# Two-layer network: polynomial approximator with sparse LoRA experts, then selective scan

A Trainium2 kernel in raw Bass, and a series of changes to it. Each change is traced through the code, then its result is given.

The kernel walks 1024 tokens in `NB` = 4 blocks of 256. `PROLOGUE` prepares block 0, and each `BODY` pass runs the layer-1 scan and output of one block while it computes layer 0 and the scan's inputs for the next; `LAST` finishes block 3. The sync engine streams weight chunks through the four-slot `ring` and through the pairs `down_sb` and `gate_sb`. The tensor engine accumulates in PSUM, and the vector, scalar and gpsimd engines work on SBUF tiles that are reused by index, such as `gcl[:, i % 2, :]` and `gg[:, i % 3, :]`. Every engine follows the same step lists, and counting semaphores whose thresholds are computed from the block index `c` and the step index `i` order reads and writes.

## The inputs

The reference program's inputs, by name, type and shape:

~~~text
L0_attn_hidden_states: float32 [1, 1024, 512]
L0_attn_up_w: float32 [128, 512]
L0_attn_gate_w: float32 [128, 512]
L0_attn_local_point: float32 [128]
L0_attn_local_approx_output: float32 [512, 128]
L0_attn_fuse_weight: float32 [512, 128, 6]
L0_attn_discount_factor: float32 [6]
L0_attn_ffn_gate_w: float32 [1248, 512]
L0_attn_ffn_up_w: float32 [1248, 512]
L0_attn_ffn_down_w: float32 [512, 1248]
L0_ffn_W_base: float32 [512, 512]
L0_ffn_b_base: float32 [512]
L0_ffn_W_router: float32 [8, 512]
L0_ffn_b_router: float32 [8]
L0_ffn_lora_A: float32 [8, 512, 16]
L0_ffn_lora_B: float32 [8, 16, 512]
L1_attn_W_in: float32 [2048, 512]
L1_attn_conv_w: float32 [1024, 4]
L1_attn_conv_b: float32 [1024]
L1_attn_W_x: float32 [64, 1024]
L1_attn_W_dt: float32 [1024, 32]
L1_attn_b_dt: float32 [1024]
L1_attn_A_log: float32 [1024, 16]
L1_attn_D: float32 [1024]
L1_attn_W_out: float32 [512, 1024]
L1_ffn_w: float32 [512, 512]
L1_ffn_b: float32 [512]
L1_ffn_lora_a: float32 [512, 16]
L1_ffn_lora_b: float32 [16, 512]
~~~

## The kernel

This version passes the check below.

~~~python
from contextlib import ExitStack
import concourse.bass as bass
from concourse import mybir
F32 = mybir.dt.float32
ALU = mybir.AluOpType
ACT = mybir.ActivationFunctionType
AX_X = mybir.AxisListType.X
P = 128
T = 1024
TB = 256
NB = T // TB
TC = TB // P
H = 512
KH = H // P
F = 1280
NF = F // P
G = 6
MIN_ORDER = 4
THD = 2.5
E, R0 = 8, 16
DI = 1024
NJ = DI // P
NS = 16
NH = NS // 2
NK = 2 * NJ
KC = 4
RT = 32
RX = 16
LORA_SCALE = 2.0
A_LOG_MAX = 80.0
SP_OPS = 10
FLOOR = -40.0
CW = 1024
UPG, BASE, GU, WXP, F1, WO, WX = 0, 1, 3, 13, 14, 16, 20
NCHUNK = 24
RING = 4
C_LORA_A, C_LORA_B, C_LAO, C_FUSE = 0, 512, 1024, 1536
C_ROUTER = C_FUSE + G * H
C_ALOG = C_ROUTER + KH * E
C_LA1 = C_ALOG + NJ * NS
C_VEC = C_LA1 + KH * RX
V_LP, V_B0, V_CW, V_CB, V_BDT, V_D, V_B1 = 0, 1, 5, 37, 45, 53, 61
V_DISC, V_BR = 65, 71
NRES = C_VEC + V_BR + E
K_ID, K_MEAN, K_RMS, K_INV, K_EPS = 0, 128, 256, 384, 392
NCONST = 394
def scan_order():
    slots = []
    for k in range(NK):
        j, early, late = k // 2, [], []
        early.append(("add0", k))
        if k % 2 == 0 and j + 1 < NJ:
            early.append(("dg_a", j + 1))
        if k + 1 < NK:
            early += [("exp", k + 1), ("mul", k + 1)]
        early += [("scan", k), ("cmul", k)]
        if k % 2 == 0 and j + 1 < NJ:
            late += [("dg_b", j + 1), ("dg_c", j + 1)]
        if k >= 2:
            late.append(("red", k - 2))
            if k % 2:
                late.append(("fin", (k - 3) // 2))
        slots.append((early, late))
    slots.append(([("red", NK - 2), ("red", NK - 1), ("fin", NJ - 1)], []))
    return slots
def layer0_order():
    out = [("mean0", 0, 4), ("var0", 0, 4), ("router", 0, 4), ("updelta", 0, 8), ("lora", 0, 4), ("power", 0, 0),
           ("experts", 0, 2), ("gu", 0, 8), ("base", 0, 16), ("gu", 1, 8), ("hmul", 0, 0)]
    for f in range(NF):
        out.append(("down", f, 4))
        if f + 2 < NF:
            out.append(("gu", f + 2, 8))
        if f + 1 < NF:
            out.append(("hmul", f + 1, 0))
    out += [("taylor", 0, 28), ("loraout", 0, 4), ("x1", 0, 0)]
    return out
def phase_a(with_layer0):
    slots, rest = scan_order(), layer0_order() if with_layer0 else []
    total, done, out = sum(w for _, _, w in rest) or 1, 0, []
    for k, (early, late) in enumerate(slots):
        out += early
        while rest and (done < total * (k + 1) / NK or k >= NK - 1):
            s, i, w = rest.pop(0)
            done += w
            out.append(("next", s, i))
        out += late
    return out
def pre_order():
    out = []
    for c in range(4):
        out.append(("winx", c))
        if c:
            out.append(("conv", c - 1))
        if c > 1:
            out.append(("csilu", c - 2))
    out += [("conv", 3), ("csilu", 2), ("csilu", 3), ("wx", 0), ("rms", 0), ("dg_a", 0)]
    out += [("bc", i) for i in range(4)] + [("dg_b", 0), ("dg_c", 0)] + [("bc", i) for i in range(4, 8)]
    out += [("keepx", 0)]
    out += [("exp", 0), ("mul", 0)] + [("bc", i) for i in range(8, 16)]
    return out
PROLOGUE = ([("next", s, i) for s, i, _ in layer0_order()] + [("next", "mean1", 0), ("next", "var1", 0)]
            + [("next",) + s for s in pre_order()])
OUT_STEPS = [("ffn1a", 0), ("ffn1", 0), ("next", "mean1", 0), ("wout", 0), ("wout", 1), ("next", "var1", 0),
             ("wout", 2), ("wout", 3), ("out", 0)]
BODY = ([("next", "xload", 0)] + phase_a(True) + OUT_STEPS + [("next",) + s for s in pre_order()] + [("store", 0)])
LAST = phase_a(False) + [s for s in OUT_STEPS if s[0] != "next"] + [("store", 0)]
def streamed(order):
    out = []
    for s in order:
        nxt = s[0] == "next"
        s, i = (s[1:] if nxt else s)[:2]
        if s in ("updelta", "wx"):
            out.append(({"updelta": UPG, "wx": WXP}[s], 0, nxt))
        elif s in ("base", "ffn1"):
            out += [({"base": BASE, "ffn1": F1}[s], kk, nxt) for kk in range(2)]
        elif s in ("gu", "wout", "winx"):
            out.append(({"gu": GU, "wout": WO, "winx": WX}[s], i, nxt))
        elif s in ("down", "dg_a"):
            out.append((s, i, nxt))
    return out
def in_ring(order):
    return [c for c in streamed(order) if c[0] not in ("down", "dg_a")]
def run(eng, step):
    def stretch(order, first, b, turns):
        n = first
        for s in order:
            nxt = s[0] == "next"
            step(s[-2], s[-1], b + 1 if nxt else b, (n, turns))
            n += len(in_ring([s]))
    stretch(PROLOGUE, 0, -1, 0)
    with eng.Fori(0, NB - 1) as b:
        stretch(BODY, N0, b, b)
    stretch(LAST, N0 + N1 * (NB - 1), NB - 1, 0)
N0, N1 = len(in_ring(PROLOGUE)), len(in_ring(BODY))
assert N1 % RING == 0
def bc_rows(i):
    part, r = i // 4, 2 * (i % 4)
    return (part // 2) * NH + r, part % 2
def after(eng, sem, n):
    if not isinstance(n, int) or n > 0:
        eng.wait_ge(sem, n)
def build(nc, xT, chunks, down_w, gate_w, res, wdt, lb1, consts, outT):
    with ExitStack() as ctx:
        def sb(name, shape):
            return ctx.enter_context(nc.sbuf_tensor(name, shape, F32))
        def bank(name, shape=(P, 2, TB)):
            return ctx.enter_context(nc.psum_tensor(name, list(shape), F32))
        def sem(name):
            return ctx.enter_context(nc.semaphore(name))
        ring = sb("ring", [P, RING, CW])
        resw = sb("resw", [P, NRES])
        down_sb = sb("down_sb", [P, 2, H])
        gate_sb = sb("gate_sb", [P, 2, H])
        wdt_sb = sb("wdt_sb", [RT, DI])
        lb1_sb = sb("lb1_sb", [RX, H])
        cst = sb("cst", [P, NCONST])
        negA = sb("negA", [P, NJ, NS])
        cm = sb("cm", [P, G])
        nlp = sb("nlp", [P, 1])
        ones8 = sb("ones8", [P, E])
        cum = sb("cum", [P, TC, E])
        x_sb = sb("x_sb", [P, KH, TB])
        xn0 = sb("xn0", [P, KH, TB])
        sq = sb("sq", [P, KH, TB])
        rstd = sb("rstd", [P, TB])
        up = sb("up", [P, TB])
        delta = sb("delta", [P, TB])
        keep = sb("keep", [P, TB])
        q = sb("q", [P, G, TB])
        z8 = sb("z8", [P, TC, E])
        zs = sb("zs", [P, TC, E])
        tau = sb("tau", [P, TC])
        wrep = sb("wrep", [P, TC, P])
        hw = sb("hw", [P, TB])
        gcl = sb("gcl", [P, 2, TB])
        sig = sb("sig", [P, 2, TB])
        h = sb("h", [P, 3, TB])
        xres = sb("xres", [P, KH, TB])
        xn1 = sb("xn1", [P, KH, TB])
        xpad = sb("xpad", [P, NJ, TB + KC - 1])
        u = sb("u", [P, NJ, TB])
        bct = sb("bct", [P, TB])
        Bb = sb("Bb", [P, NS, TB])
        Cb = sb("Cb", [P, NS, TB])
        xb = sb("xb", [P, TB])
        ee = sb("ee", [P, TB])
        ww = sb("ww", [P, TB])
        gs = sb("gs", [P, TB])
        gg = sb("gg", [P, 3, TB])
        dt = sb("dt", [P, 2, TB])
        du = sb("du", [P, 2, TB])
        e0 = sb("e0", [P, 2, NS])
        c0 = sb("c0", [P, 2, NH])
        hprev = sb("hprev", [P, NJ, NS])
        dA = sb("dA", [P, 2, NH, TB])
        bs = sb("bs", [P, 4, NH, TB])
        fa = sb("fa", [P, TB])
        ha = sb("ha", [RX, TB])
        cv, cs = q[:, 0:4, :], sig
        ssm, rr = h[:, 0, :], h[:, 1, :]
        def vec(i, rows=P):
            return resw[0:rows, C_VEC + i:C_VEC + i + 1]
        ident = cst[:, K_ID:K_ID + P]
        mean_w = cst[:, K_MEAN:K_MEAN + P]
        rms_w = cst[:, K_RMS:K_RMS + P]
        inv_k = cst[:, K_INV:K_INV + E]
        lora_a = resw[:, C_LORA_A:C_LORA_A + KH * P].rearrange("p (k m) -> p k m", k=KH)
        lora_b = resw[:, C_LORA_B:C_LORA_B + H]
        lao = resw[:, C_LAO:C_LAO + H]
        fuse = resw[:, C_FUSE:C_FUSE + G * H].rearrange("p (g m) -> p g m", g=G)
        router = resw[:, C_ROUTER:C_ROUTER + KH * E].rearrange("p (k m) -> p k m", k=KH)
        a_log = resw[:, C_ALOG:C_ALOG + NJ * NS]
        la1 = resw[:, C_LA1:C_LA1 + KH * RX].rearrange("p (k m) -> p k m", k=KH)
        disc = resw[:, C_VEC + V_DISC:C_VEC + V_DISC + G]
        b_router = resw[:, C_VEC + V_BR:C_VEC + V_BR + E]
        pair = [bank("pair0"), bank("pair1")]
        acc = [bank("acc0"), bank("acc1")]
        ybank = bank("ybank")
        small = bank("small")
        side = [bank("side0"), bank("side1")]
        s_res, s_setup_act, s_setup_dve = sem("s_res"), sem("s_setup_act"), sem("s_setup_dve")
        s_chunk = [sem(f"s_chunk{i}") for i in range(RING)]
        s_downw = [sem("s_downw0"), sem("s_downw1")]
        s_gatew = [sem("s_gatew0"), sem("s_gatew1")]
        s_basew, s_f1w, s_wo = sem("s_basew"), sem("s_f1w"), sem("s_wo")
        s_x = sem("s_x")
        s_mean = [sem("s_mean0"), sem("s_mean1")]
        s_xc = [sem("s_xc0"), sem("s_xc1")]
        s_sq = [sem("s_sq0"), sem("s_sq1")]
        s_var = [sem("s_var0"), sem("s_var1")]
        s_rstd = [sem("s_rstd0"), sem("s_rstd1")]
        s_xn = [sem("s_xn0"), sem("s_xn1")]
        s_router, s_sparse = sem("s_router"), sem("s_sparse")
        s_ud, s_uds, s_pow, s_tay = sem("s_ud"), sem("s_uds"), sem("s_pow"), sem("s_tay")
        s_lora, s_wt, s_hw = sem("s_lora"), sem("s_wt"), sem("s_hw")
        s_gu, s_gcl, s_sig, s_silu, s_h, s_down = (sem("s_gu"), sem("s_gcl"), sem("s_sig"), sem("s_silu"),
                                                  sem("s_h"), sem("s_down"))
        s_acc0, s_x1, s_keepx = sem("s_acc0"), sem("s_x1"), sem("s_keepx")
        s_winx, s_xpad, s_conv, s_csig, s_u, s_halo = (sem("s_winx"), sem("s_xpad"), sem("s_conv"), sem("s_csig"),
                                                       sem("s_u"), sem("s_halo"))
        s_ssm, s_ssq, s_rms, s_rr, s_bct = sem("s_ssm"), sem("s_ssq"), sem("s_rms"), sem("s_rr"), sem("s_bct")
        s_bc, s_bce = sem("s_bc"), sem("s_bce")
        s_dg, s_xb, s_gcg, s_e, s_w, s_ln, s_m = (sem("s_dg"), sem("s_xb"), sem("s_gcg"), sem("s_e"), sem("s_w"),
                                                  sem("s_ln"), sem("s_m"))
        s_dt, s_du, s_gsig, s_gg = sem("s_dt"), sem("s_du"), sem("s_gsig"), sem("s_gg")
        s_e0, s_exp, s_c0, s_mul, s_add0, s_scan, s_hprev, s_cmul, s_red, s_fa, s_z = (
            sem("s_e0"), sem("s_exp"), sem("s_c0"), sem("s_mul"), sem("s_add0"), sem("s_scan"), sem("s_hprev"),
            sem("s_cmul"), sem("s_red"), sem("s_fa"), sem("s_z"))
        s_ffn1a, s_ha, s_ffn1, s_acc1, s_out, s_store = (sem("s_ffn1a"), sem("s_ha"), sem("s_ffn1"), sem("s_acc1"),
                                                         sem("s_out"), sem("s_store"))
        NRESDMA = 4
        block = ctx.enter_context(nc.Block())
        @block.sync
        def _(sp):
            def ring_used(kind, i, c):
                sem_, n = {UPG: (s_ud, c + 1), BASE: (s_basew, 2 * c + i + 1), GU: (s_gu, NF * c + i + 1),
                           WXP: (s_ssm, c + 1), F1: (s_f1w, 2 * c + i + 1), WO: (s_wo, 4 * c + i + 1),
                           WX: (s_winx, 4 * c + i + 1)}[kind]
                sp.wait_ge(sem_, n)
            def load(order, first, b, before):
                ahead = list(before)
                for kind, i, nxt in streamed(order):
                    c = b + 1 if nxt else b
                    if kind == "down":
                        after(sp, s_down, NF * c + i - 1)
                        sp.dma_start(down_sb[:, i % 2, :], down_w[i]).then_inc(s_downw[i % 2], 16)
                    elif kind == "dg_a":
                        after(sp, s_dg, NJ * c + i - 1)
                        sp.dma_start(gate_sb[:, i % 2, :], gate_w[i]).then_inc(s_gatew[i % 2], 16)
                    else:
                        if len(ahead) >= RING:
                            ring_used(*ahead[-RING])
                        slot = first % RING
                        sp.dma_start(ring[:, slot, :], chunks[kind + i]).then_inc(s_chunk[slot], 16)
                        ahead.append((kind, i, c))
                        first += 1
            def tail(order, b):
                return [(kind, i, b + 1 if nxt else b) for kind, i, nxt in in_ring(order)][-RING:]
            sp.dma_start(x_sb[:, :, :], xT[:, :, 0:TB]).then_inc(s_x, 16)
            sp.dma_start(cst[:, :], consts).then_inc(s_res, 16)
            sp.dma_start(resw[:, :], res).then_inc(s_res, 16)
            sp.dma_start(wdt_sb[:, :], wdt).then_inc(s_res, 16)
            sp.dma_start(lb1_sb[:, :], lb1).then_inc(s_res, 16)
            load(PROLOGUE, 0, -1, [])
            with sp.Fori(0, NB - 1) as b:
                load(BODY, N0, b, tail(BODY, b - 1))
            load(LAST, N0 + N1 * (NB - 1), NB - 1, tail(BODY, NB - 2))
            sp.wait_ge(s_store, 16 * NB)
        @block.tensor
        def _(pe):
            pe.wait_ge(s_res, 16 * NRESDMA)
            def chunk(n, more=0):
                at = n[0] + more
                pe.wait_ge(s_chunk[at % RING], 16 * (at // RING + 1) + 16 * (N1 // RING) * n[1])
                return ring[:, at % RING, :]
            def mm(out, w, x, start, stop):
                return nc.tensor.matmul(out, w, x, start=start, stop=stop, skip_group_check=True)
            def norm_sum(l, c, out, src):
                for k in range(KH):
                    m = mm(out, mean_w, src[:, k, :], k == 0, k == KH - 1)
                return m
            def step(s, i, c, t):
                if s in ("mean0", "mean1"):
                    l = int(s[-1])
                    src = x_sb
                    if l == 0:
                        pe.wait_ge(s_x, 16 * c + 16)
                        after(pe, s_bct, c)
                    else:
                        pe.wait_ge(s_x1, KH * c + KH)
                        after(pe, s_ha, c)
                    norm_sum(l, c, small[:, 0, :], src).then_inc(s_mean[l], 1)
                elif s in ("var0", "var1"):
                    l = int(s[-1])
                    pe.wait_ge(s_sq[l], c + 1)
                    norm_sum(l, c, small[:, 1, :], sq).then_inc(s_var[l], 1)
                elif s == "router":
                    pe.wait_ge(s_xn[0], c + 1)
                    for tc in range(TC):
                        for k in range(KH):
                            m = mm(small[:, 0, tc * E:(tc + 1) * E], xn0[:, k, tc * P:(tc + 1) * P],
                                   router[:, k, :], k == 0, k == KH - 1)
                    m.then_inc(s_router, 1)
                elif s == "updelta":
                    after(pe, s_bce, NK * c)
                    w = chunk(t).rearrange("p (k m) -> p k m", k=KH)
                    for half in range(2):
                        for k in range(KH):
                            m = mm(pair[0][:, half, :], w[:, k, half * P:(half + 1) * P], xn0[:, k, :],
                                   k == 0, k == KH - 1)
                    m.then_inc(s_ud, 1)
                elif s == "lora":
                    for k in range(KH):
                        m = mm(pair[1][:, 1, :], lora_a[:, k, :], xn0[:, k, :], k == 0, k == KH - 1)
                elif s == "experts":
                    pe.wait_ge(s_sparse, SP_OPS * c + SP_OPS)
                    for tc in range(TC):
                        m = nc.tensor.matmul(pair[1][:, 0, tc * P:(tc + 1) * P], wrep[:, tc, :], ident,
                                             start=True, stop=True, is_transpose=True, skip_group_check=True)
                    m.then_inc(s_lora, 1)
                elif s == "gu":
                    if i == 0:
                        pe.wait_ge(s_uds, 3 * c + 3)
                    elif i == 1:
                        pe.wait_ge(s_hw, c + 1)
                    else:
                        pe.wait_ge(s_h, NF * c + i - 1)
                    w = chunk(t).rearrange("p (k m) -> p k m", k=KH)
                    for half in range(2):
                        for k in range(KH):
                            m = mm(pair[i % 2][:, half, :], w[:, k, half * P:(half + 1) * P], xn0[:, k, :],
                                   k == 0, k == KH - 1)
                    m.then_inc(s_gu, 1)
                elif s == "base":
                    after(pe, s_out, KH * c - KH)
                    for kk in range(2):
                        w = chunk(t, kk).rearrange("p (k m) -> p k m", k=2)
                        for k in range(2):
                            for mt in range(KH):
                                m = mm(acc[mt // 2][:, mt % 2, :], w[:, k, mt * P:(mt + 1) * P],
                                       xn0[:, 2 * kk + k, :], kk == 0 and k == 0 and mt % 2 == 0, False)
                        m.then_inc(s_basew, 1)
                elif s == "down":
                    pe.wait_ge(s_h, NF * c + i + 1)
                    pe.wait_ge(s_downw[i % 2], 16 * (NF // 2) * c + 16 * (i // 2 + 1))
                    for mt in range(KH):
                        m = mm(acc[mt // 2][:, mt % 2, :], down_sb[:, i % 2, mt * P:(mt + 1) * P], h[:, i % 3, :],
                               False, False)
                    m.then_inc(s_down, 1)
                elif s == "taylor":
                    for mt in range(KH):
                        m = mm(acc[mt // 2][:, mt % 2, :], lao[:, mt * P:(mt + 1) * P], up[:, :], False, False)
                    pe.wait_ge(s_tay, 4 * c + 4)
                    pe.wait_ge(s_pow, 9 * c + 9)
                    for g in range(G):
                        for mt in range(KH):
                            m = mm(acc[mt // 2][:, mt % 2, :], fuse[:, g, mt * P:(mt + 1) * P], q[:, g, :],
                                   False, False)
                elif s == "loraout":
                    pe.wait_ge(s_hw, c + 1)
                    for mt in range(KH):
                        m = mm(acc[mt // 2][:, mt % 2, :], lora_b[:, mt * P:(mt + 1) * P], hw[:, :],
                               False, True)
                    m.then_inc(s_acc0, 1)
                elif s == "winx":
                    pe.wait_ge(s_xn[1], c + 1)
                    if i >= 2:
                        pe.wait_ge(s_xpad, 4 * c + i - 1)
                    else:
                        after(pe, s_gcg, NJ * c)
                    w = chunk(t).rearrange("p (k m) -> p k m", k=KH)
                    for half in range(2):
                        for k in range(KH):
                            m = mm(side[i % 2][:, half, :], w[:, k, half * P:(half + 1) * P], xn1[:, k, :],
                                   k == 0, k == KH - 1)
                    m.then_inc(s_winx, 1)
                elif s == "wx":
                    w_x = chunk(t).rearrange("p (k m) -> p k m", k=NJ)
                    for k in range(NJ):
                        pe.wait_ge(s_u, NJ * c + k + 1)
                        m = mm(small[:, 0, :], w_x[:, k, :], u[:, k, :], k == 0, k == NJ - 1)
                    m.then_inc(s_ssm, 1)
                elif s == "rms":
                    pe.wait_ge(s_ssq, 2 * c + 2)
                    mm(small[:, 1, :], rms_w, sq[:, 0, :], True, True).then_inc(s_rms, 1)
                elif s == "bc":
                    if i < 2:
                        pe.wait_ge(s_h, NF * c + NF)
                        pe.wait_ge(s_bct, c + 1)
                    else:
                        pe.wait_ge(s_bce, NK * c + i - 1)
                    for half in range(2):
                        n, which = bc_rows(i)
                        row = RT + NS * which + n + half
                        m = mm(pair[i % 2][:, half, :], cst[:, K_ID + row:K_ID + row + 1].to_broadcast([P, P]),
                               bct[:, :], True, True)
                    m.then_inc(s_bc, 1)
                elif s == "dg_a":
                    pe.wait_ge(s_bct, c + 1)
                    if i < 2:
                        pe.wait_ge(s_xpad, 4 * c + 4)
                    else:
                        pe.wait_ge(s_gcg, NJ * c + i - 1)
                        pe.wait_ge(s_xb, NJ * c + i - 1)
                    mm(side[i % 2][:, 0, :], wdt_sb[:, i * P:(i + 1) * P], bct[0:RT, :], True, True)
                    pe.wait_ge(s_gatew[i % 2], 16 * (NJ // 2) * c + 16 * (i // 2 + 1))
                    for k in range(KH):
                        m = mm(side[i % 2][:, 1, :], gate_sb[:, i % 2, k * P:(k + 1) * P], xn1[:, k, :],
                               k == 0, k == KH - 1)
                    m.then_inc(s_dg, 1)
                elif s == "red":
                    j, hn = i // 2, i % 2
                    pe.wait_ge(s_cmul, NK * c + i + 1)
                    if hn == 0:
                        after(pe, s_fa, NJ * c + j)
                    for n in range(NH):
                        m = mm(ybank[:, 0, :], ident, bs[:, i % 4, n, :], hn == 0 and n == 0,
                               hn == 1 and n == NH - 1)
                    m.then_inc(s_red, 1)
                elif s == "ffn1a":
                    for k in range(KH):
                        m = mm(small[0:RX, 0, :], la1[:, k, :], xn1[:, k, :], k == 0, k == KH - 1)
                    m.then_inc(s_ffn1a, 1)
                elif s == "ffn1":
                    if isinstance(c, int):
                        pe.wait_ge(s_out, KH * c)
                    else:
                        pe.wait_ge(s_x1, KH * c + 2 * KH)
                    for kk in range(2):
                        w = chunk(t, kk).rearrange("p (k m) -> p k m", k=2)
                        for k in range(2):
                            for mt in range(KH):
                                m = mm(acc[mt // 2][:, mt % 2, :], w[:, k, mt * P:(mt + 1) * P],
                                       xn1[:, 2 * kk + k, :], kk == 0 and k == 0 and mt % 2 == 0, False)
                        m.then_inc(s_f1w, 1)
                    pe.wait_ge(s_ha, c + 1)
                    for mt in range(KH):
                        m = mm(acc[mt // 2][:, mt % 2, :], lb1_sb[:, mt * P:(mt + 1) * P], ha[:, :], False, False)
                    m.then_inc(s_ffn1, 1)
                elif s == "wout":
                    pe.wait_ge(s_z, NJ * c + 2 * i + 2)
                    w = chunk(t).rearrange("p (k m) -> p k m", k=2)
                    for k in range(2):
                        for mt in range(KH):
                            m = mm(acc[mt // 2][:, mt % 2, :], w[:, k, mt * P:(mt + 1) * P], u[:, 2 * i + k, :],
                                   False, i == 3 and k == 1)
                    m.then_inc(s_wo, 1)
            run(pe, step)
        @block.vector
        def _(dve):
            V = nc.vector
            V.memset(hprev[:, :, :], 0.0).then_inc(s_setup_dve, 1)
            V.memset(dA[:, :, :, 0:1], 0.0).then_inc(s_setup_dve, 1)
            V.memset(ones8[:, :], 1.0).then_inc(s_setup_dve, 1)
            V.memset(xpad[:, :, 0:KC - 1], 0.0).then_inc(s_halo, 1)
            dve.wait_ge(s_res, 16 * NRESDMA)
            V.tensor_scalar(negA[:, :, :].rearrange("p j n -> p (j n)"), a_log, A_LOG_MAX, None,
                            ALU.min).then_inc(s_setup_dve, 1)
            V.tensor_scalar(nlp[:, :], vec(V_LP), -1.0, None, ALU.mult).then_inc(s_setup_dve, 1)
            dve.wait_ge(s_setup_act, 2)
            V.tensor_scalar(negA[:, :, :], negA[:, :, :], -1.0, None, ALU.mult).then_inc(s_setup_dve, 1)
            def step(s, i, c, _n):
                if s in ("mean0", "mean1"):
                    l = int(s[-1])
                    xn = (xn0, xn1)[l]
                    dve.wait_ge(s_mean[l], c + 1)
                    if l == 1:
                        after(dve, s_ffn1, c)
                    V.tensor_tensor(xn[:, :, :], x_sb[:, :, :],
                                    small[:, 0, :].unsqueeze(1).to_broadcast([P, KH, TB]),
                                    ALU.subtract).then_inc(s_xc[l], 1)
                elif s in ("var0", "var1"):
                    l = int(s[-1])
                    xn = (xn0, xn1)[l]
                    dve.wait_ge(s_rstd[l], 2 * c + 2)
                    V.tensor_tensor(xn[:, :, :], xn[:, :, :], rstd[:, :].unsqueeze(1).to_broadcast([P, KH, TB]),
                                    ALU.mult).then_inc(s_xn[l], 1)
                elif s == "router":
                    dve.wait_ge(s_router, c + 1)
                    at = SP_OPS * c
                    V.tensor_tensor(z8[:, :, :], small[:, 0, 0:TC * E].rearrange("p (a b) -> p a b", a=TC),
                                    b_router.unsqueeze(1).to_broadcast([P, TC, E]), ALU.add).then_inc(s_sparse, 1)
                    dve.wait_ge(s_sparse, at + 1)
                    V.tensor_copy(cum[:, :, :], z8[:, :, :])
                    for tc in range(TC):
                        V.max(zs[:, tc, :], z8[:, tc, :]).then_inc(s_sparse, 1)
                    for tc in range(TC):
                        dve.wait_ge(s_sparse, at + 2 + tc)
                        V.tensor_tensor_scan(cum[:, tc, :], ones8[:, :], zs[:, tc, :], 0.0, ALU.mult,
                                             ALU.add).then_inc(s_sparse, 1)
                    dve.wait_ge(s_sparse, at + 5)
                    V.scalar_tensor_tensor(zs[:, :, :], cum[:, :, :], -1.0,
                                           inv_k.unsqueeze(1).to_broadcast([P, TC, E]), ALU.add,
                                           ALU.mult).then_inc(s_sparse, 1)
                    dve.wait_ge(s_sparse, at + 6)
                    V.tensor_reduce(tau[:, :], zs[:, :, :], AX_X, ALU.max).then_inc(s_sparse, 1)
                    dve.wait_ge(s_sparse, at + 7)
                    for tc in range(TC):
                        V.tensor_scalar(z8[:, tc, :], z8[:, tc, :], tau[:, tc:tc + 1], 0.0, ALU.subtract,
                                        ALU.max).then_inc(s_sparse, 1)
                    dve.wait_ge(s_sparse, at + 9)
                    V.tensor_copy(wrep[:, :, :].rearrange("p a (e r) -> p a e r", e=E),
                                  z8[:, :, :].unsqueeze(3).to_broadcast([P, TC, E, R0])).then_inc(s_sparse, 1)
                elif s == "power":
                    dve.wait_ge(s_uds, 3 * c + 3)
                    V.tensor_scalar(keep[:, :], keep[:, :], THD, None, ALU.is_le).then_inc(s_pow, 1)
                    for g in range(G):
                        if g:
                            dve.wait_ge(s_pow, 9 * c + g + 1)
                        V.tensor_tensor(q[:, g, :], q[:, g - 1, :] if g else up[:, :], delta[:, :],
                                        ALU.mult).then_inc(s_pow, 1)
                    for n, g in enumerate(range(MIN_ORDER, G)):
                        dve.wait_ge(s_pow, 9 * c + 7)
                        V.scalar_tensor_tensor(q[:, g, :], q[:, g, :], cm[:, g:g + 1], keep[:, :], ALU.mult,
                                               ALU.mult).then_inc(s_pow, 1)
                elif s == "experts":
                    dve.wait_ge(s_wt, c + 1)
                    V.tensor_tensor(hw[:, :], pair[1][:, 1, :], hw[:, :], ALU.mult).then_inc(s_hw, 1)
                elif s == "gu":
                    dve.wait_ge(s_gu, NF * c + i + 1)
                    after(dve, s_h, NF * c + i - 1 if i > 1 else NF * c)
                    V.tensor_scalar(gcl[:, i % 2, :], pair[i % 2][:, 0, :], FLOOR, None, ALU.max).then_inc(s_gcl, 1)
                elif s == "hmul":
                    dve.wait_ge(s_silu, NF * c + i + 1)
                    after(dve, s_down, NF * c + i - 2 if i > 2 else NF * c)
                    V.tensor_tensor(h[:, i % 3, :], gcl[:, i % 2, :], pair[i % 2][:, 1, :],
                                    ALU.mult).then_inc(s_h, 1)
                elif s == "x1":
                    dve.wait_ge(s_acc0, c + 1)
                    for mt in range(KH):
                        V.scalar_tensor_tensor(x_sb[:, mt, :], acc[mt // 2][:, mt % 2, :], vec(V_B0 + mt),
                                               x_sb[:, mt, :], ALU.add, ALU.add).then_inc(s_x1, 1)
                elif s == "conv":
                    dve.wait_ge(s_xpad, 4 * c + i + 1)
                    after(dve, s_u, NJ * c + 2 * i - 2 if i > 1 else NJ * c)
                    for tap in range(KC + 1):
                        for d in range(2):
                            j = 2 * i + d
                            acc_ = cv[:, j % 4, :]
                            if tap:
                                dve.wait_ge(s_conv, 40 * c + 10 * i + 2 * tap - 1 + d)
                            if tap == 0:
                                V.tensor_scalar(acc_, xpad[:, j, 0:TB], vec(V_CW + KC * j), vec(V_CB + j), ALU.mult,
                                                ALU.add).then_inc(s_conv, 1)
                            elif tap < KC:
                                V.scalar_tensor_tensor(acc_, xpad[:, j, tap:tap + TB], vec(V_CW + KC * j + tap),
                                                       acc_, ALU.mult, ALU.add).then_inc(s_conv, 1)
                            else:
                                V.tensor_scalar(acc_, acc_, FLOOR, None, ALU.max).then_inc(s_conv, 1)
                    if i == 3:
                        V.tensor_copy(xpad[:, :, 0:KC - 1], xpad[:, :, TB:TB + KC - 1]).then_inc(s_halo, 1)
                elif s == "rms":
                    dve.wait_ge(s_rr, 2 * c + 2)
                    V.tensor_tensor(bct[:, :], ssm, rr, ALU.mult).then_inc(s_bct, 1)
                elif s == "keepx":
                    after(dve, s_store, 16 * c)
                    V.tensor_copy(xres[:, :, :], x_sb[:, :, :]).then_inc(s_keepx, 1)
                elif s == "dg_a":
                    dve.wait_ge(s_dg, NJ * c + i + 1)
                    dve.wait_ge(s_xb, NJ * c + i + 1)
                    after(dve, s_z, NJ * c + i - 2 if i > 2 else NJ * c)
                    V.tensor_scalar(gg[:, i % 3, :], side[i % 2][:, 1, :], FLOOR, None, ALU.max).then_inc(s_gcg, 1)
                elif s == "dg_b":
                    dve.wait_ge(s_e, 2 * NJ * c + 2 * i + 2)
                    after(dve, s_m, NJ * c + i)
                    V.tensor_scalar(ww[:, :], ee[:, :], 1.0, None, ALU.add).then_inc(s_w, 1)
                    dve.wait_ge(s_w, 2 * NJ * c + 2 * i + 1)
                    V.scalar_tensor_tensor(ee[:, :], ww[:, :], -1.0, ee[:, :], ALU.add,
                                           ALU.subtract).then_inc(s_w, 1)
                elif s == "dg_c":
                    dve.wait_ge(s_ln, NJ * c + i + 1)
                    V.scalar_tensor_tensor(xb[:, :], xb[:, :], 0.0, ww[:, :], ALU.max, ALU.add).then_inc(s_m, 1)
                elif s == "mul":
                    j, hn = i // 2, i % 2
                    dve.wait_ge(s_du, NJ * c + j + 1)
                    dve.wait_ge(s_bce, NK * c + 8 * hn + 4)
                    after(dve, s_red, NK * c + i - 3 if i > 3 else NK * c)
                    V.tensor_tensor(bs[:, i % 4, :, :], Bb[:, hn * NH:hn * NH + NH, :],
                                    du[:, j % 2, :].unsqueeze(1).to_broadcast([P, NH, TB]),
                                    ALU.mult).then_inc(s_mul, 1)
                    dve.wait_ge(s_e0, NJ * c + j + 1)
                    after(dve, s_hprev, NK * c)
                    V.tensor_tensor(c0[:, i % 2, :], e0[:, j % 2, hn * NH:hn * NH + NH],
                                    hprev[:, j, hn * NH:hn * NH + NH], ALU.mult).then_inc(s_c0, 1)
                elif s == "add0":
                    dve.wait_ge(s_c0, NK * c + i + 1)
                    dve.wait_ge(s_mul, NK * c + i + 1)
                    V.tensor_tensor(bs[:, i % 4, :, 0:1], bs[:, i % 4, :, 0:1], c0[:, i % 2, :].unsqueeze(2),
                                    ALU.add).then_inc(s_add0, 1)
                elif s == "scan":
                    dve.wait_ge(s_exp, NK * c + i + 1)
                    dve.wait_ge(s_add0, NK * c + i + 1)
                    flat = bs[:, i % 4, :, :].rearrange("p n t -> p (n t)")
                    V.tensor_tensor_scan(flat, dA[:, i % 2, :, :].rearrange("p n t -> p (n t)"), flat, 0.0, ALU.mult,
                                         ALU.add).then_inc(s_scan, 1)
                    dve.wait_ge(s_scan, NK * c + i + 1)
                    V.tensor_copy(hprev[:, i // 2, (i % 2) * NH:(i % 2) * NH + NH].unsqueeze(2),
                                  bs[:, i % 4, :, TB - 1:TB]).then_inc(s_hprev, 1)
                elif s == "fin":
                    dve.wait_ge(s_red, NK * c + 2 * i + 2)
                    after(dve, s_z, NJ * c + i)
                    V.scalar_tensor_tensor(fa[:, :], u[:, i, :], vec(V_D + i), ybank[:, 0, :], ALU.mult,
                                           ALU.add).then_inc(s_fa, 1)
                    dve.wait_ge(s_fa, NJ * c + i + 1)
                    dve.wait_ge(s_gg, NJ * c + i + 1)
                    V.tensor_tensor(u[:, i, :], fa[:, :], gg[:, i % 3, :], ALU.mult).then_inc(s_z, 1)
                elif s == "out":
                    dve.wait_ge(s_wo, 4 * c + 4)
                    dve.wait_ge(s_keepx, c + 1)
                    for mt in range(KH):
                        V.scalar_tensor_tensor(xres[:, mt, :], acc[mt // 2][:, mt % 2, :], vec(V_B1 + mt),
                                               xres[:, mt, :], ALU.add, ALU.add).then_inc(s_out, 1)
            run(dve, step)
        @block.scalar
        def _(act):
            A = nc.scalar.activation
            act.wait_ge(s_res, 16 * NRESDMA)
            A(cm[:, :], disc, ACT.Exp, scale=-1.0).then_inc(s_setup_act, 1)
            act.wait_ge(s_setup_dve, 4)
            A(negA[:, :, :], negA[:, :, :], ACT.Exp).then_inc(s_setup_act, 1)
            def sigmoid(out, src, sem_, at):
                A(out, src, ACT.Exp, scale=-1.0).then_inc(sem_, 1)
                act.wait_ge(sem_, at + 1)
                A(out, out, ACT.Ln, bias=1.0).then_inc(sem_, 1)
                act.wait_ge(sem_, at + 2)
                A(out, out, ACT.Exp, scale=-1.0).then_inc(sem_, 1)
            def step(s, i, c, _n):
                if s == "xload":
                    act.wait_ge(s_keepx, c)
                    act.dma_start(x_sb[:, :, :], xT[:, :, bass.ds(c * TB, TB)]).then_inc(s_x, 16)
                elif s == "store":
                    act.wait_ge(s_out, KH * c + KH)
                    act.dma_start(outT[:, :, bass.ds(c * TB, TB)], xres[:, :, :]).then_inc(s_store, 16)
                elif s in ("mean0", "mean1"):
                    l = int(s[-1])
                    act.wait_ge(s_xc[l], c + 1)
                    A(sq[:, :, :], (xn0, xn1)[l][:, :, :], ACT.Square).then_inc(s_sq[l], 1)
                elif s in ("var0", "var1"):
                    l = int(s[-1])
                    act.wait_ge(s_var[l], c + 1)
                    A(rstd[:, :], small[:, 1, :], ACT.Ln, bias=cst[:, K_EPS:K_EPS + 1]).then_inc(s_rstd[l], 1)
                    act.wait_ge(s_rstd[l], 2 * c + 1)
                    A(rstd[:, :], rstd[:, :], ACT.Exp, scale=-0.5).then_inc(s_rstd[l], 1)
                elif s == "updelta":
                    act.wait_ge(s_ud, c + 1)
                    after(act, s_acc0, c)
                    act.wait_ge(s_setup_dve, 5)
                    A(up[:, :], pair[0][:, 0, :], ACT.Copy).then_inc(s_uds, 1)
                    A(delta[:, :], pair[0][:, 1, :], ACT.Identity, bias=nlp[:, :]).then_inc(s_uds, 1)
                    A(keep[:, :], pair[0][:, 1, :], ACT.Abs, bias=nlp[:, :]).then_inc(s_uds, 1)
                elif s == "power":
                    act.wait_ge(s_pow, 9 * c + 7)
                    for g in range(MIN_ORDER):
                        A(q[:, g, :], q[:, g, :], ACT.Copy, scale=cm[:, g:g + 1]).then_inc(s_tay, 1)
                elif s == "experts":
                    act.wait_ge(s_lora, c + 1)
                    A(hw[:, :], pair[1][:, 0, :], ACT.Copy).then_inc(s_wt, 1)
                elif s == "gu":
                    act.wait_ge(s_gcl, NF * c + i + 1)
                    sigmoid(sig[:, i % 2, :], gcl[:, i % 2, :], s_sig, 3 * (NF * c + i))
                elif s == "winx":
                    act.wait_ge(s_winx, 4 * c + i + 1)
                    act.wait_ge(s_halo, c + 1)
                    A(xpad[:, 2 * i:2 * i + 2, KC - 1:], side[i % 2][:, :, :], ACT.Copy).then_inc(s_xpad, 1)
                elif s == "csilu":
                    for d in range(2):
                        j = 2 * i + d
                        act.wait_ge(s_conv, 40 * c + 10 * i + 9 + d)
                        if j >= 2:
                            act.wait_ge(s_u, NJ * c + j - 1)
                        sigmoid(cs[:, d, :], cv[:, j % 4, :], s_csig, 3 * (NJ * c + j))
                elif s == "wx":
                    act.wait_ge(s_ssm, c + 1)
                    A(ssm, small[:, 0, :], ACT.Copy).then_inc(s_ssq, 1)
                    A(sq[:, 0, :], small[:, 0, :], ACT.Square).then_inc(s_ssq, 1)
                elif s == "rms":
                    act.wait_ge(s_rms, c + 1)
                    A(rr, small[:, 1, :], ACT.Ln, bias=cst[:, K_EPS + 1:K_EPS + 2]).then_inc(s_rr, 1)
                    act.wait_ge(s_rr, 2 * c + 1)
                    A(rr, rr, ACT.Exp, scale=-0.5).then_inc(s_rr, 1)
                elif s == "bc":
                    n, which = bc_rows(i)
                    act.wait_ge(s_bc, NK * c + i + 1)
                    after(act, s_cmul if which else s_mul, NK * c)
                    A((Cb if which else Bb)[:, n:n + 2, :], pair[i % 2][:, :, :], ACT.Copy).then_inc(s_bce, 1)
                elif s == "dg_a":
                    act.wait_ge(s_dg, NJ * c + i + 1)
                    after(act, s_dt, NJ * c + i)
                    A(xb[:, :], side[i % 2][:, 0, :], ACT.Identity, bias=vec(V_BDT + i)).then_inc(s_xb, 1)
                    act.wait_ge(s_xb, NJ * c + i + 1)
                    A(ee[:, :], xb[:, :], ACT.Abs).then_inc(s_e, 1)
                    act.wait_ge(s_e, 2 * NJ * c + 2 * i + 1)
                    A(ee[:, :], ee[:, :], ACT.Exp, scale=-1.0).then_inc(s_e, 1)
                elif s == "dg_b":
                    act.wait_ge(s_gcg, NJ * c + i + 1)
                    after(act, s_gg, NJ * c + i)
                    sigmoid(gs[:, :], gg[:, i % 3, :], s_gsig, 3 * (NJ * c + i))
                elif s == "dg_c":
                    act.wait_ge(s_w, 2 * NJ * c + 2 * i + 2)
                    A(ww[:, :], ww[:, :], ACT.Ln).then_inc(s_ln, 1)
                elif s == "exp":
                    j, hn = i // 2, i % 2
                    act.wait_ge(s_dt, NJ * c + j + 1)
                    act.wait_ge(s_setup_dve, 6)
                    if hn == 0:
                        after(act, s_c0, NK * c + 2 * j - 2 if j > 1 else NK * c)
                        A(e0[:, j % 2, :], negA[:, j, :], ACT.Exp, scale=dt[:, j % 2, 0:1]).then_inc(s_e0, 1)
                    after(act, s_scan, NK * c + i - 1 if i > 1 else NK * c)
                    for n in range(NH):
                        m = A(dA[:, i % 2, n, 1:TB], dt[:, j % 2, 1:TB], ACT.Exp,
                              scale=negA[:, j, hn * NH + n:hn * NH + n + 1])
                    m.then_inc(s_exp, 1)
                elif s == "ffn1a":
                    act.wait_ge(s_ffn1a, c + 1)
                    A(ha[:, :], small[0:RX, 0, :], ACT.Copy, scale=LORA_SCALE).then_inc(s_ha, 1)
            run(act, step)
        @block.gpsimd
        def _(pool):
            TT = nc.gpsimd.tensor_tensor
            def step(s, i, c, _n):
                if s == "gu":
                    pool.wait_ge(s_sig, 3 * (NF * c + i) + 3)
                    TT(gcl[:, i % 2, :], gcl[:, i % 2, :], sig[:, i % 2, :], ALU.mult).then_inc(s_silu, 1)
                elif s == "csilu":
                    after(pool, s_z, NJ * c)
                    after(pool, s_wo, 4 * c)
                    for d in range(2):
                        j = 2 * i + d
                        pool.wait_ge(s_csig, 3 * (NJ * c + j) + 3)
                        TT(u[:, j, :], cv[:, j % 4, :], cs[:, d, :], ALU.mult).then_inc(s_u, 1)
                elif s == "dg_b":
                    pool.wait_ge(s_gsig, 3 * (NJ * c + i) + 3)
                    TT(gg[:, i % 3, :], gg[:, i % 3, :], gs[:, :], ALU.mult).then_inc(s_gg, 1)
                elif s == "dg_c":
                    pool.wait_ge(s_m, NJ * c + i + 1)
                    after(pool, s_exp, NK * c + 2 * i - 2 if i > 1 else NK * c)
                    TT(dt[:, i % 2, :], xb[:, :], ee[:, :], ALU.subtract).then_inc(s_dt, 1)
                    pool.wait_ge(s_dt, NJ * c + i + 1)
                    after(pool, s_mul, NK * c + 2 * i - 2 if i > 1 else NK * c)
                    TT(du[:, i % 2, :], dt[:, i % 2, :], u[:, i, :], ALU.mult).then_inc(s_du, 1)
                elif s == "cmul":
                    j, hn = i // 2, i % 2
                    pool.wait_ge(s_hprev, NK * c + i + 1)
                    pool.wait_ge(s_bce, NK * c + 8 * hn + 8)
                    TT(bs[:, i % 4, :, :], bs[:, i % 4, :, :], Cb[:, hn * NH:hn * NH + NH, :],
                       ALU.mult).then_inc(s_cmul, 1)
            run(pool, step)
_L0A, _L0F, _L1A, _L1F = "L0_attn_", "L0_ffn_", "L1_attn_", "L1_ffn_"
def kernel(**inputs):
    import numpy as np
    import concourse.bacc as _bacc
    from concourse.bass_utils import run_bass_kernel_spmd as _run
    a = {k: np.asarray(v) for k, v in inputs.items()}
    f32 = np.float32
    def rows(w, k):
        return w.reshape(k, P, -1).transpose(1, 0, 2).reshape(P, -1)
    def wide(w, f):
        out = np.zeros((w.shape[0], f), f32)
        out[:, :w.shape[1]] = w
        return out
    def col(v):
        return v.reshape(-1, P).T
    g, up = wide(a[_L0A + "ffn_gate_w"].T, F), wide(a[_L0A + "ffn_up_w"].T, F)
    down = wide(a[_L0A + "ffn_down_w"], F).T
    base, w1, wo = a[_L0F + "W_base"].T, a[_L1F + "w"].T, a[_L1A + "W_out"].T
    w_in = a[_L1A + "W_in"].T
    chunks = np.zeros((NCHUNK, P, CW), f32)
    chunks[UPG] = rows(np.concatenate([a[_L0A + "up_w"].T, a[_L0A + "gate_w"].T], 1), KH)
    for i in range(2):
        chunks[BASE + i] = rows(base[2 * P * i:2 * P * (i + 1)], 2)
        chunks[F1 + i] = rows(w1[2 * P * i:2 * P * (i + 1)], 2)
    for i in range(NF):
        chunks[GU + i] = rows(np.concatenate([g[:, P * i:P * (i + 1)], up[:, P * i:P * (i + 1)]], 1), KH)
    chunks[WXP] = rows(wide(a[_L1A + "W_x"].T, P), NJ)
    for i in range(4):
        chunks[WO + i] = rows(wo[2 * P * i:2 * P * (i + 1)], 2)
        chunks[WX + i] = rows(w_in[:, 2 * P * i:2 * P * (i + 1)], KH)
    down_w = down.reshape(NF, P, H)
    gate_w = np.stack([rows(w_in[:, DI + P * j:DI + P * (j + 1)], KH) for j in range(NJ)])
    res = np.zeros((P, NRES), f32)
    res[:, C_LORA_A:C_LORA_A + KH * P] = rows(a[_L0F + "lora_A"].transpose(1, 0, 2).reshape(H, P), KH)
    res[:, C_LORA_B:C_LORA_B + H] = a[_L0F + "lora_B"].reshape(P, H)
    res[:, C_LAO:C_LAO + H] = a[_L0A + "local_approx_output"].T
    res[:, C_FUSE:C_FUSE + G * H] = a[_L0A + "fuse_weight"].transpose(1, 2, 0).reshape(P, G * H)
    res[:, C_ROUTER:C_ROUTER + KH * E] = rows(a[_L0F + "W_router"].T, KH)
    res[:, C_ALOG:C_ALOG + NJ * NS] = rows(a[_L1A + "A_log"], NJ)
    res[:, C_LA1:C_LA1 + KH * RX] = rows(a[_L1F + "lora_a"], KH)
    v = res[:, C_VEC:]
    v[:, V_LP] = a[_L0A + "local_point"]
    v[:, V_B0:V_B0 + KH] = col(a[_L0F + "b_base"])
    v[:, V_CW:V_CW + NJ * KC] = rows(a[_L1A + "conv_w"], NJ)
    v[:, V_CB:V_CB + NJ] = col(a[_L1A + "conv_b"])
    v[:, V_BDT:V_BDT + NJ] = col(a[_L1A + "b_dt"])
    v[:, V_D:V_D + NJ] = col(a[_L1A + "D"])
    v[:, V_B1:V_B1 + KH] = col(a[_L1F + "b"])
    v[:, V_DISC:V_DISC + G] = a[_L0A + "discount_factor"]
    v[:, V_BR:V_BR + E] = a[_L0F + "b_router"]
    cst = np.zeros((P, NCONST), f32)
    cst[:, K_ID:K_ID + P] = np.eye(P)
    cst[:, K_MEAN:K_MEAN + P] = 1.0 / H
    for lo, n in ((0, RT), (RT, NS), (RT + NS, NS)):
        cst[lo:lo + n, K_RMS + lo:K_RMS + lo + n] = 1.0 / n
    cst[:, K_INV:K_INV + E] = 1.0 / np.arange(1, E + 1)
    cst[:, K_EPS], cst[:, K_EPS + 1] = 1e-5, 1e-6
    arrays = {
        "x_t": rows(a[_L0A + "hidden_states"][0].T, KH).reshape(P, KH, T), "chunks": chunks, "down_w": down_w,
        "gate_w": gate_w, "res": res, "wdt": a[_L1A + "W_dt"].T, "lb1": a[_L1F + "lora_b"], "consts": cst,
    }
    arrays = {k: np.ascontiguousarray(w) for k, w in arrays.items()}
    nc = _bacc.Bacc("TRN2", target_bir_lowering=False, num_devices=1)
    args = [nc.dram_tensor(k, w.shape, F32, kind="ExternalInput").ap() for k, w in arrays.items()]
    out = nc.dram_tensor("out_t", (P, KH, T), F32, kind="ExternalOutput").ap()
    build(nc, *args, out)
    r = _run(nc, [arrays], core_ids=[0])
    got = r.results[0]["out_t"]
    return got.transpose(2, 1, 0).reshape(1, T, H)
~~~

## The check

Each version is built for the chip and then run in the instruction-level simulator with its race detector on. The run must end, and the outputs must be finite and agree with the reference within bounds. A version can fail by a data race (a PSUM bank conflict among them), a semaphore race, a deadlock, NaN or inf, wrong values, a read of memory that it has not written, or a refusal by the build. The simulator fills memory that was never written with NaN and refuses most reads of bytes that still belong to an earlier tile.

## Change 1, to the kernel above

~~~diff
--- before.py
+++ after.py
@@ -27,7 +27,7 @@
 RT = 32
 RX = 16
 LORA_SCALE = 2.0
-A_LOG_MAX = 80.0
+A_LOG_MAX = 88.0
 SP_OPS = 10
 FLOOR = -40.0
 CW = 1024
~~~

The change raises `A_LOG_MAX`, the cap that `ALU.min` puts on `a_log` before the exponential that fills `negA`, from 80.0 to 88.0. Two things are to be checked: whether `negA` stays finite in float32 for an entry at the new cap, and whether the `exp` step yields finite `e0` and `dA` for every product of `dt` and `negA`.

`V.tensor_scalar(negA[:, :, :].rearrange("p j n -> p (j n)"), a_log, A_LOG_MAX, None,` writes 88.0 for every entry at or above the cap, and the scalar engine's `ACT.Exp` makes that e^88 = 1.65e38. The largest float32 is 3.40e38, and the later multiplication by -1.0 changes only the sign. `negA` itself stays finite.

The room left above such an entry is a factor of 3.40e38 / 1.65e38 = 2.06. With `hn == 0` the `exp` step first issues `A(e0[:, j % 2, :], negA[:, j, :], ACT.Exp, scale=dt[:, j % 2, 0:1])`, which forms `negA` times `dt` in float32 before the function. `dt` is a softplus of `xb`, and no line bounds it from above; it passes 2.06 once `xb` passes 1.92, an ordinary value for a projection plus a bias.

There the scaled input of `e0` is -inf, ahead of any `dA` activation. The Trainium skill ("ScalarE: Activation LUTs") gives exp of -inf as 0, so a chip would not be harmed, but the check accepts no infinity.

Verdict: it produces NaN or inf.

Result: the version produced NaN or inf.

~~~text
NonfiniteError: dt.float32@negA_set:[[128, 128], [1, 16]]_scaled_and_biased has 377 nonfinite elements, 18.408203125%
~~~

## Change 2, to the kernel above

~~~diff
--- before.py
+++ after.py
@@ -128,7 +128,8 @@
             step(s[-2], s[-1], b + 1 if nxt else b, (n, turns))
             n += len(in_ring([s]))
     stretch(PROLOGUE, 0, -1, 0)
-    with eng.Fori(0, NB - 1) as b:
+    stretch(BODY, N0, 0, 0)
+    with eng.Fori(1, NB - 1) as b:
         stretch(BODY, N0, b, b)
     stretch(LAST, N0 + N1 * (NB - 1), NB - 1, 0)
 N0, N1 = len(in_ring(PROLOGUE)), len(in_ring(BODY))
@@ -282,7 +283,8 @@
             sp.dma_start(wdt_sb[:, :], wdt).then_inc(s_res, 16)
             sp.dma_start(lb1_sb[:, :], lb1).then_inc(s_res, 16)
             load(PROLOGUE, 0, -1, [])
-            with sp.Fori(0, NB - 1) as b:
+            load(BODY, N0, 0, tail(BODY, -1))
+            with sp.Fori(1, NB - 1) as b:
                 load(BODY, N0, b, tail(BODY, b - 1))
             load(LAST, N0 + N1 * (NB - 1), NB - 1, tail(BODY, NB - 2))
             sp.wait_ge(s_store, 16 * NB)
@@ -634,6 +636,7 @@
         @block.scalar
         def _(act):
             A = nc.scalar.activation
+            act.preload_act_table_set("natural_log_exp_and_others")
             act.wait_ge(s_res, 16 * NRESDMA)
             A(cm[:, :], disc, ACT.Exp, scale=-1.0).then_inc(s_setup_act, 1)
             act.wait_ge(s_setup_dve, 4)
~~~

The change peels the first `BODY` pass out of both loops, with block index the integer 0, and preloads an activation table set. Two things are to be checked: whether the peeled pass's `ffn1`, which takes the `isinstance(c, int)` branch, overwrites `acc` only after the next block's `x1` has read it, and whether `tail(BODY, -1)` names the four chunks that `PROLOGUE` loaded last.

The peeled `ffn1` has `c` = 0, so `pe.wait_ge(s_out, KH * c)` asks for 0 and holds nothing. The weights in `layer0_order` sum to 194, all spent before `x1`, so `phase_a` emits `x1` in slot 15, ahead of that slot's `("red", 13)` and `("fin", 6)`. On the vector queue the four reads of `acc` by `x1` of block 1 thus precede `fin` 6, which raises `s_fa` to 7. `red` 14, in slot 16, waits for `s_fa` at `NJ * c + j` = 7. The Trainium skill ("PSUM — Partial Sum Buffer") calls the vector queue strict FIFO and has matmuls start and complete in program order. `red` 14, `red` 15, `ffn1a` and `ffn1` therefore follow those reads.

The last four ring entries of `BODY` are `winx` 1, 2, 3 and `wx`, all marked next, so `tail(BODY, -1)` gives them block 0. `PROLOGUE` ends with the same `pre_order()` for block 0. The first peeled load replaces `winx` 1 after `s_winx` reaches 2. The preloaded set holds exp and ln and touches no tile.

Verdict: it passes the check.

Result: the version passed the check.

## Change 3, to the kernel above

~~~diff
--- before.py
+++ after.py
@@ -664,7 +664,7 @@
                 elif s == "updelta":
                     act.wait_ge(s_ud, c + 1)
                     after(act, s_acc0, c)
-                    act.wait_ge(s_setup_dve, 5)
+                    act.wait_ge(s_setup_dve, 4)
                     A(up[:, :], pair[0][:, 0, :], ACT.Copy).then_inc(s_uds, 1)
                     A(delta[:, :], pair[0][:, 1, :], ACT.Identity, bias=nlp[:, :]).then_inc(s_uds, 1)
                     A(keep[:, :], pair[0][:, 1, :], ACT.Abs, bias=nlp[:, :]).then_inc(s_uds, 1)
@@ -721,7 +721,7 @@
                 elif s == "exp":
                     j, hn = i // 2, i % 2
                     act.wait_ge(s_dt, NJ * c + j + 1)
-                    act.wait_ge(s_setup_dve, 6)
+                    act.wait_ge(s_setup_dve, 5)
                     if hn == 0:
                         after(act, s_c0, NK * c + 2 * j - 2 if j > 1 else NK * c)
                         A(e0[:, j % 2, :], negA[:, j, :], ACT.Exp, scale=dt[:, j % 2, 0:1]).then_inc(s_e0, 1)
~~~

The change lowers the `s_setup_dve` thresholds on the scalar engine, from 5 to 4 in `updelta` and from 6 to 5 in `exp`. Two things are to be checked: whether the waits before `exp` order its reads of `negA` after the final negation, and whether the wait on `s_ud` orders the write of `nlp` before the `delta` and `keep` activations read it.

The vector engine raises `s_setup_dve` six times: three memsets, the `ALU.min` into `negA`, `nlp` as the fifth, and the negation of `negA` as the sixth. In `exp` the line before the lowered wait is `act.wait_ge(s_dt, NJ * c + j + 1)`. The gpsimd engine raises `s_dt` in `dg_c` after `pool.wait_ge(s_m, NJ * c + i + 1)`, and `s_m` is raised by a vector `scalar_tensor_tensor` that stands behind all the setup in that engine's strict FIFO queue. A first `s_dt` thus already means that the negation is complete, so the `e0` and `dA` activations read final `negA` values with the threshold at 5.

`delta` and `keep` take `nlp` as bias after `act.wait_ge(s_ud, c + 1)`. The tensor engine raises `s_ud` in `updelta`. Ahead of it in the same queue stands `router`, which waits for `s_xn[0]` at `c + 1`. That count comes from the vector multiply of `var0`, issued behind the write of `nlp`. Matmuls complete in program order, so `s_ud` at 1 covers `nlp` although the threshold of 4 does not.

Verdict: it passes the check.

Result: the version passed the check.

## Change 4, to the kernel above

~~~diff
--- before.py
+++ after.py
@@ -538,7 +538,6 @@
                     V.tensor_tensor(hw[:, :], pair[1][:, 1, :], hw[:, :], ALU.mult).then_inc(s_hw, 1)
                 elif s == "gu":
                     dve.wait_ge(s_gu, NF * c + i + 1)
-                    after(dve, s_h, NF * c + i - 1 if i > 1 else NF * c)
                     V.tensor_scalar(gcl[:, i % 2, :], pair[i % 2][:, 0, :], FLOOR, None, ALU.max).then_inc(s_gcl, 1)
                 elif s == "hmul":
                     dve.wait_ge(s_silu, NF * c + i + 1)
~~~

The change removes the vector engine's `s_h` wait in `gu`, ahead of the write to `gcl[:, i % 2, :]`. Two things are to be checked: whether the wait on `s_gu` implies that `hmul` of `i - 2` has read that slot for `i > 1`, and whether for `i` of 0 and 1 it implies that the previous block's last `hmul` reads of `gcl` are complete.

Slot `i % 2` of `gcl` is last read by `hmul` of `i - 2`, whose increment brings `s_h` to `NF * c + i - 1`. The remaining wait asks for `s_gu` at `NF * c + i + 1`, raised by the last matmul of the tensor engine's `gu` of `i`. For `i` of 2 to 9 that step opens with `pe.wait_ge(s_h, NF * c + i - 1)`, the very count that the vector wait named. That `hmul` in turn waited for `s_silu`, behind the sigmoid and the gpsimd product, so every other use of the slot is finished too.

For `i` of 0 and 1 the last readers are `hmul` 8 and 9 of block `c - 1`, which bring `s_h` to `NF * c`. The tensor engine's `down` 9 of that block waits for `s_h` at `NF * (c - 1) + 9 + 1`, which is `NF * c`. It stands ahead of `gu` 0 and `gu` 1 of block `c` in the tensor queue, and matmuls complete in program order. Hence `s_gu` at `NF * c + 1` implies those reads. In block 0 there is no earlier reader.

Verdict: it passes the check.

Result: the version passed the check.

## Change 5, on top of change 3

~~~diff
--- before.py
+++ after.py
@@ -578,7 +578,6 @@
                 elif s == "dg_a":
                     dve.wait_ge(s_dg, NJ * c + i + 1)
                     dve.wait_ge(s_xb, NJ * c + i + 1)
-                    after(dve, s_z, NJ * c + i - 2 if i > 2 else NJ * c)
                     V.tensor_scalar(gg[:, i % 3, :], side[i % 2][:, 1, :], FLOOR, None, ALU.max).then_inc(s_gcg, 1)
                 elif s == "dg_b":
                     dve.wait_ge(s_e, 2 * NJ * c + 2 * i + 2)
@@ -664,7 +663,7 @@
                 elif s == "updelta":
                     act.wait_ge(s_ud, c + 1)
                     after(act, s_acc0, c)
-                    act.wait_ge(s_setup_dve, 4)
+                    act.wait_ge(s_setup_dve, 5)
                     A(up[:, :], pair[0][:, 0, :], ACT.Copy).then_inc(s_uds, 1)
                     A(delta[:, :], pair[0][:, 1, :], ACT.Identity, bias=nlp[:, :]).then_inc(s_uds, 1)
                     A(keep[:, :], pair[0][:, 1, :], ACT.Abs, bias=nlp[:, :]).then_inc(s_uds, 1)
~~~

The change removes the vector engine's `s_z` wait in `dg_a` and puts the `s_setup_dve` threshold in `updelta` back to 5. Two things are to be checked: whether the remaining waits order `fin`'s read of `gg[:, i % 3, :]` for `i - 3` before `dg_a` overwrites it, and whether the previous block's last reads of `gg` precede `dg_a` for `i` below 3.

In block 0, `fin` 0 stands in the late part of slot 3. Its second operation reads `gg[:, i % 3, :]` at index 0 and raises `s_z` to 1. `dg_a` 3 stands in the early part of slot 4 and writes index 3 % 3 = 0, with only `add0` 4 between them on the vector queue. Its waits are 4 on `s_dg` and 4 on `s_xb`. Behind these the tensor engine needs `s_gcg` and `s_xb` at 2, and the scalar engine needs `s_dt` at 3, from `dg_c` 2 in slot 2. `add0` 4 waits only on `mul` 4, from slot 3's early part. All of these are raised without that read. The Trainium skill ("VectorE: DVE Perf Modes") calls the gap between vector operations no visibility fence, and the race detector wants a semaphore: the write of `gg` races with `fin` 0's read.

For `i` below 3 the tensor queue has already passed `wout` 3, which waits for all eight `s_z` increments of the previous block, so that place holds. The threshold of 5 covers `nlp` and plays no part.

Verdict: it fails with a data race.

Result: the version failed with a data race.

~~~text
RaceCondition: Single-core race (core 0)
WRITE(gg) without proper synchronization with prior op READ(gg) which is DVE instruction #159, but this WRITE is only synchronized with DVE instructions through #158.
Prior Instruction I-2244 : DVE TensorTensor wait:S[s_gg]>=R[DVE_tmp_2062] out=[dt.float32@u_set:[[2048, 128], [1, 256]]] in=[dt.float32@fa_set:[[256, 128], [1, 256]], dt.float32@gg_set:[[768, 128], [1, 256]]] op=AluOpType.mult  update:S[s_z]++1
[cut]
~~~

## Change 6, to the kernel above

~~~diff
--- before.py
+++ after.py
@@ -664,7 +664,7 @@
                 elif s == "updelta":
                     act.wait_ge(s_ud, c + 1)
                     after(act, s_acc0, c)
-                    act.wait_ge(s_setup_dve, 5)
+                    act.wait_ge(s_setup_dve, 4)
                     A(up[:, :], pair[0][:, 0, :], ACT.Copy).then_inc(s_uds, 1)
                     A(delta[:, :], pair[0][:, 1, :], ACT.Identity, bias=nlp[:, :]).then_inc(s_uds, 1)
                     A(keep[:, :], pair[0][:, 1, :], ACT.Abs, bias=nlp[:, :]).then_inc(s_uds, 1)
~~~

The change lowers the scalar engine's `s_setup_dve` threshold in `updelta` from 5 to 4 and leaves the threshold in `exp` at 6. Two things are to be checked: whether the chain through `s_xn[0]` and `s_ud` orders the write of `nlp` before the `delta` and `keep` activations read it as bias, and whether the wait in `exp` still covers the final negation of `negA`.

The write of `nlp` makes the fifth `s_setup_dve` increment, so a threshold of 4 no longer names it; 4 was already awaited in the scalar engine's own setup. `delta` and `keep` also stand behind `act.wait_ge(s_ud, c + 1)`. The last `updelta` matmul raises `s_ud`, and ahead of it on the tensor queue `router` executes `pe.wait_ge(s_xn[0], c + 1)`. `s_xn[0]` is raised by the vector multiply in `var0`, which stands behind the `nlp` operation on a strict FIFO queue. With matmuls completing in program order, `s_ud` at 1 means that `nlp` has been written before either bias is read. The `up` copy reads no setup value.

In `exp` the line `act.wait_ge(s_setup_dve, 6)` stands. The sixth increment belongs to the multiplication of `negA` by -1.0, which itself waits for `s_setup_act` at 2, the count reached when the scalar `Exp` over `negA` ends. A value of 6 needs all six increments, so `e0` and `dA` read the negated `negA`. `updelta` reads no part of `negA`, so its lower threshold leaves that order intact.

Verdict: it passes the check.

Result: the version passed the check.
